# A change to a kernel

A Trainium2 kernel in raw Bass. Each change is traced through the code before it is run; then its result is given, and at the end why.

## The inputs

From the reference program:

~~~python
kernel_name = 'mk_gnn_resnorm_d4_gnn_r16_e486f7'
~~~

The reference program's inputs, by name, type and shape:

~~~text
x: float32 [3125, 128]
src: int32 [50000]
dst: int32 [50000]
edge_type_9: int32 [50000]
L0_gnn_init_w1: float32 [3, 128, 256]
L0_gnn_w1: float32 [1, 3, 256, 256]
L0_gnn_root_w1: float32 [2, 3, 128, 256]
L0_gnn_b1: float32 [2, 3, 1, 256]
L0_gnn_init_w2: float32 [3, 256, 128]
L0_gnn_w2: float32 [1, 3, 128, 128]
L0_gnn_root_w2: float32 [2, 3, 256, 128]
L0_gnn_b2: float32 [2, 3, 1, 128]
L0_gnn_gamma1: float32 [256]
L0_gnn_beta1: float32 [256]
L0_gnn_gamma2: float32 [128]
L0_gnn_beta2: float32 [128]
L1_gnn_W: float32 [128, 128]
L1_gnn_b: float32 [128]
L2_gnn_rgcn_weights: float32 [2, 19, 128, 128]
L2_gnn_rgcn_biases: float32 [2, 19, 128]
L3_gnn_W_neigh: float32 [128, 128]
L3_gnn_b_neigh: float32 [128]
L3_gnn_W_self: float32 [128, 128]
L3_gnn_b_self: float32 [128]
~~~

## The kernel

This version passes the check below. Parts that the changes do not touch are left out, as marked.

~~~python
import concourse.bass as bass
from concourse import mybir
from contextlib import ExitStack
F32, BF16, FP16, I32, U16 = (mybir.dt.float32, mybir.dt.bfloat16, mybir.dt.float16, mybir.dt.int32,
                             mybir.dt.uint16)
PE, DVE = mybir.EngineType.PE, mybir.EngineType.DVE
ALU, ACT, AX = mybir.AluOpType, mybir.ActivationFunctionType, mybir.AxisListType
P = 128
N = 3125
E = 50000
D = 128
R = 9
K = 3
HID = 256
EPS = 1e-5
NT = -(-N // P)
NP = NT * P
LAST = N - (NT - 1) * P
# ... lines 19 to 24 stand in the diff
Q4 = C // QUARTERS
S2 = 2 * R
PARTS = 3
# ... lines 28 to 33 stand in the diff
SPANS = -(-NP // SPAN)
WIDE = 448
FIRST_SPANS = 4
HOLD = 8
CUT = FIRST_SPANS * WIDE
EVEN = N + N % 2
# ... lines 40 to 42 left out
ITEMS = 576
SMALL = 2048
COUNTS = (1 << 16) - 1
MIDDLE = N // 2
LOW = 32
TWO = LOW + NT
# ... lines 49 to 57 left out
class Stage(ExitStack):
# ... lines 59 to 61 left out
    def sb(self, name, shape, dt=F32):
        return self.enter_context(self.nc.sbuf_tensor(f"{name}_{self.tag}", shape, dt))
    def psum(self, name, shape, dt=F32):
        return self.enter_context(self.nc.psum_tensor(f"{name}_{self.tag}", shape, dt))
    def sems(self, *names):
        sems = [self.nc.alloc_semaphore(f"{n}_{self.tag}") for n in names]
        self.callback(self.give_back, sems)
        return sems
    def give_back(self, sems):
        for s in sems:
            self.nc.sync.sem_clear(s)
            self.nc.release_semaphore(s)
    def block(self):
        return self.enter_context(self.nc.Block())
def load_stage(nc, k, A):
# ... lines 77 to 83 stand in the diff
            sp.wait_ge(zeroed, 1)
# ... lines 85 to 90 stand in the diff
            for i, name in enumerate(("src", "dst", "edge_type_9")):
                act.dma_start(k.edges[0:EP, i, :], A[name].rearrange("(p c) -> p c", p=EP)).then_inc(loaded, 16)
            act.wait_ge(cleared, 1)
            act.wait_ge(identified, 1)
            for first in (0, LOW):
                here = slice(first, first + NT)
                nc.scalar.copy(k.row_of[here, :, :], k.ident16[here, here, None].to_broadcast([NT, NT, P]))
        @block.vector
        def _(dve):
            done = 0
            def then(inst):
                nonlocal done
                done += 1
                inst.then_inc(step, 1)
                dve.wait_ge(step, done)
            nc.vector.memset(k.xcur[:, :, :], 0.0).then_inc(zeroed, 1)
            nc.vector.memset(k.row_of[:, :, :], 0.0).then_inc(cleared, 1)
# ... lines 108 to 115 left out
            dve.wait_ge(made, 1)
# ... lines 117 to 121 left out
            dve.wait_ge(identified, 1)
            then(nc.vector.tensor_scalar(mark[:, :], k.ident[:, :], BIG, None, ALU.mult))
            nc.vector.tensor_tensor(k.triangle[:, :], before[:, :], mark[:, :], ALU.add)
        @block.gpsimd
        def _(gp):
            nc.gpsimd.iota(k.diff[:, :], [[1, P]], base=0, channel_multiplier=-1,
                           allow_small_or_imprecise_dtypes=True).then_inc(made, 1)
# ... lines 129 to 140 stand in the diff
    B = J
    with Stage(nc, f"rank{o.key}") as c:
        sb = c.sb
        ps = c.psum("ps", [P, 8, 512])
        ints = sb("ints", [P, 4, W], I32)
        tile_of = sb("tile_of", [P, W], FP16)
# ... lines 147 to 149 left out
        base = sb("base", [TWO, W])
# ... lines 151 to 156 left out
        after = sb("chunk_is_after_tile", [NT, C], BF16)
        best = sb("best", [P, 2, W], F32)
        pos = sb("pos", [P, W], F32)
        filled = sb("slot_is_filled", [P, W], F32)
        step, hot, totaled, sized, begun, based, ended, filled_in, higher, listed = c.sems(
            "step", "hot", "totaled", "sized", "begun", "based", "ended", "filled_in", "higher", "listed")
        edged, preceded = c.sems("edged", "preceded")
        if not o.key:
            dinvT = sb("dinv_turned", [NT, P])
            flipped, kept, grouped, evicted = c.sems("flipped", "kept", "grouped", "evicted")
# ... lines 167 to 169 left out
        block = c.block()
        def tiles_from_edges(e, then):
            then(nc.vector.tensor_single_scalar(ints[e, 0, :], k.edges[e, o.key, :], 7, ALU.arith_shift_right))
            then(nc.vector.tensor_copy(tile_of[e, :], ints[e, 0, :]))
        def codes_from_edges(e, then):
# ... lines 175 to 184 stand in the diff
            then(nc.vector.scalar_tensor_tensor(pos[e, :], ints[e, 0, :], -64.0, filled[e, :], ALU.add, ALU.mult))
            then(nc.vector.tensor_scalar(tile_of[e, :], pos[e, :], 64.0, None, ALU.add))
        def codes_from_list(e, then):
# ... lines 188 to 199 stand in the diff
            def _(sp):
                sp.dma_start(by_src.rearrange("(t p) f -> p t f", p=P),
                             k.xcur[:, None, 0:R, :].rearrange("p o r f -> p o (r f)").to_broadcast([P, NT, R * D])
                             ).then_inc(k.filled, 16)
        @block.vector
        def _(dve):
            done = 0
            def then(inst):
                nonlocal done
                done += 1
                inst.then_inc(step, 1)
                dve.wait_ge(step, done)
# ... lines 212 to 226 left out
            nc.vector.tensor_copy(size[:, 3:4], upto[:, W - 1:W]).then_inc(edged, 1)
# ... lines 228 to 235 left out
            nc.vector.scalar_tensor_tensor(size[:, 0:1], sizei[:, 4:5], 1.0, sizei[:, 3:4], ALU.add,
                                           ALU.subtract).then_inc(sized, 1)
# ... lines 238 to 247 left out
            nc.vector.tensor_scalar(after[:, :], k.iota[0:NT, 0:C], size[0:NT, 1:2], None, ALU.is_ge).then_inc(ended, 1)
            for b in range(NT):
                dve.wait_ge(filled_in, b + 1)
                place = ps[e, 3 + b % B, 0:W]
                if b < 2:
                    nc.vector.tensor_copy(best[e, b, :], place).then_inc(higher, 1)
                else:
                    dve.wait_ge(higher, b - 1)
                    nc.vector.tensor_tensor(best[e, b % 2, :], best[e, b % 2, :], place, ALU.max).then_inc(higher, 1)
# ... lines 257 to 266 left out
                    nc.vector.tensor_scalar_min(o.chunk_of[:, :], o.chunk_of[:, :], float(CHUNKS - 1))
            dve.wait_ge(higher, NT)
            then(nc.vector.tensor_tensor(pos[e, :], best[e, 0, :], best[e, 1, :], ALU.max))
            then(nc.vector.tensor_scalar(ints[e, 0, :], pos[e, :], -BIG, None, ALU.add))
            nc.vector.tensor_single_scalar(ints[e, 1, :], ints[e, 0, :], P - 1, ALU.bitwise_and)
# ... lines 272 to 278 stand in the diff
            nc.vector.tensor_copy(o.chunk_in[e, :], ints[e, 2, :])
        @block.scalar
        def _(act):
            if not o.key:
                act.wait_ge(flipped, 1)
                nc.scalar.copy(dinvT[:, :], ps[0:NT, 1, 0:P]).then_inc(kept, 1)
                for g in range(2 * FOURS):
                    tiles = four(g)
                    act.wait_ge(grouped, g + 1)
                    to = k.xT if g < FOURS else k.dinv_row
                    nc.scalar.copy(to[:, tiles.start * P:tiles.stop * P], ps[:, 3 + g % B, 0:len(tiles) * P]).then_inc(evicted, 1)
        @block.tensor
        def _(pe):
            def rows_turned(groups):
                for g in groups if not o.key else ():
                    if g >= B:
                        pe.wait_ge(evicted, g - B + 1)
                    for v, t in enumerate(four(g)):
                        place = ps[:, 3 + g % B, v * P:v * P + P]
# ... lines 298 to 322 left out
            for b in range(NT):
                place = ps[0:ROWS, 3 + b % B, 0:W]
# ... lines 325 to 327 left out
                nc.tensor.matmul(place, k.row_of[:, b, 0:ROWS], parts[:, :], start=False, stop=True).then_inc(filled_in, 1)
                if b == 1:
                    pe.wait_ge(ended, 1)
                    nc.tensor.matmul(ps[:, 1, 0:NT], k.ones_f[:, :], diag[:, :], start=True, stop=True)
                    nc.tensor.matmul(ps[:, 0, 0:C], shared[0:NT, 0:1].to_broadcast([NT, P]), after[:, :], start=True, stop=True)
                    for h in range(QUARTERS):
                        nc.tensor.matmul(ps[0:Q4, 1, LOW + h:LOW + h + 1], after[:, h * Q4:h * Q4 + Q4], shared[0:NT, 0:1],
# ... lines 335 to 415 stand in the diff
            codes = c.sb("codes", [P, C])
            codei = c.sb("codei", [P, 3, C], I32)
            filled = c.sb("filled", [P, C])
            digits = c.sb("digits", [P, 2, C])
            turned = c.sb("digits_turned", [Q4, 2, QUARTERS, P], FP16)
            pick = c.sb("pick", [Q4, QUARTERS, EC], FP16)
            whole = c.sb("row_codes", [P, EC])
# ... lines 423 to 425 left out
            closed, step, copied, flipped, evicted, picked, joined = c.sems(
# ... lines 427 to 429 left out
            def _(pe):
# ... lines 431 to 434 left out
                pe.wait_ge(copied, 1)
# ... lines 436 to 447 left out
            def _(act):
                for n in (0, 1):
                    act.wait_ge(flipped, n + 1)
                    nc.scalar.copy(turned[:, n, :, :].rearrange("p h f -> p (h f)"), ps_turn[:, n, :]).then_inc(evicted, 1)
            @block.vector
            def _(dve):
                for h in range(QUARTERS):
                    last_pick = nc.vector.tensor_scalar(pick[:, h, :], k.iota16[0:Q4, 0:EC], o.chunk_at[:, h:h + 1], None,
# ... lines 456 to 463 stand in the diff
                    done += 1
                    inst.then_inc(step, 1)
# ... lines 466 to 474 stand in the diff
                then(nc.vector.scalar_tensor_tensor(codes[:, :], codei[:, 1, :], 1.0, filled[:, :], ALU.add, ALU.mult))
                nc.vector.tensor_scalar(o.local[:, :], codes[:, :], -1.0, None, ALU.add)
                dve.wait_ge(joined, 1)
                then(nc.vector.tensor_scalar(wholei[:, 0, :], ps_row[:, 1, 0:EC], -1.0, 0.0, ALU.add, ALU.max))
                nc.vector.tensor_scalar(whole[:, :], ps_row[:, 0, 0:EC], float(MIDDLE), float(R), ALU.add, ALU.mult)
# ... lines 480 to 485 left out
def degree_stage(nc, k):
    with Stage(nc, "degree") as c:
# ... lines 488 to 490 left out
        step, rooted, rooting = c.sems("step", "rooted", "rooting")
        block = c.block()
        @block.vector
        def _(dve):
            nc.vector.tensor_reduce(deg[:, :], k.count[:, :, R:S2], AX.X, ALU.add).then_inc(step, 1)
            dve.wait_ge(step, 1)
# ... lines 497 to 501 left out
            nc.vector.reciprocal(k.inv_root_degree[:, :], roots[:, 0, :]).then_inc(step, 1)
            nc.vector.tensor_copy(k.root_degree[:, :], roots[:, 0, :])
            dve.wait_ge(step, 2)
            nc.vector.tensor_tensor(k.dinv[:, :], k.inv_root_degree[:, :], has[:, :], ALU.mult)
        @block.scalar
        def _(act):
            act.wait_ge(rooting, 1)
            nc.scalar.activation(roots[:, :, :], roots[:, :, :], ACT.Sqrt).then_inc(rooted, 1)
# ... lines 510 to 516 left out
    order = [r + R * inv for r in range(R) for inv in (0, 1)]
    then(nc.vector.tensor_copy(k.factor[:, :, order[-1]], half[:, :, order[-1]]))
    yield
    for s, after in zip(order[-2::-1], order[:0:-1]):
# ... lines 521 to 536 left out
def typed_tables_stage(nc, k, tag, xT, tables, got, acc):
    M = R // PARTS
    W = PARTS * D
# ... lines 540 to 543 left out
    with Stage(nc, tag) as c:
        rows = c.sb("rows", [P, J, R * D])
        ps = c.psum("ps", [P, J, 512])
        ps_own = c.psum("ps_own", [P, OWN, 512])
        stored = c.sems(*(f"stored{j}" for j in range(J)))
        multiplied, drained, own_multiplied, own_biased, own_scaled, tiled = c.sems(
            "multiplied", "drained", "own_multiplied", "own_biased", "own_scaled", "tiled")
        block = c.block()
# ... lines 552 to 557 left out
        def _(gp):
            def gather(n):
                nc.gpsimd.indirect_dma_start(
                    got[:, n, :], None, tables[0].rearrange("n (r f) -> (n r) f", f=D),
                    bass.IndirectOffsetOnAxis(ap=k.orders[0].row[:, n:n + 1], axis=0)).then_inc(
# ... lines 563 to 566 left out
            for n in range(U):
                gp.wait_ge(tiled, (needs[n] & COUNTS))
# ... lines 569 to 571 left out
            gp.wait_ge(tiled, NT)
# ... lines 573 to 618 left out
        def _(act):
            for t in range(NT):
                act.wait_ge(stored[t % J], 16 * (t // J + 1))
                nc.scalar.sem_inc(tiled, 1)
        @block.sync
        def _(sp):
            sp.wait_ge(k.filled, 16)
            for v in range(TILES):
                order, t = divmod(v, NT)
                sp.wait_ge(drained, M * v + M)
                sp.dma_start(tables[order][t * P:t * P + P, :], rows[:, v % J, :]).then_inc(stored[v % J], 16)
            for j in range(J):
                sp.wait_ge(stored[j], 16 * (TILES // J))
def batch_norm_stage(nc, k, tag, h, blocks, gamma, beta, totals):
    with Stage(nc, tag) as c:
# ... lines 634 to 638 left out
        loaded, step, centred, rooted, scaled, done_act = c.sems(
            "loaded", "step", "centred", "rooted", "scaled", "done_act")
        block = c.block()
        @block.sync
        def _(sp):
            with nc.allow_non_contiguous_dma(reason="one value per partition"):
                for n, a in enumerate((gamma, beta)):
                    sp.dma_start(params[:, n, :], a.rearrange("(b p) -> p b", p=P)).then_inc(loaded, 16)
# ... lines 647 to 649 left out
            def then(inst):
                nonlocal done
                done += 1
                inst.then_inc(step, 1)
                dve.wait_ge(step, done)
# ... lines 655 to 678 left out
def feature_stage(nc, k, tag, out, terms, bias, first_loads=(), loads=()):
    W = 400
    PARTS = NP // W
    B = out.shape[1]
    with Stage(nc, tag) as c:
        ps = c.psum("ps", [P, 8, 512])
        multiplied, drained, loaded, loaded_too = c.sems("multiplied", "drained", "loaded", "loaded_too")
        block = c.block()
        @block.sync
        def _(sp):
            with nc.allow_non_contiguous_dma(reason="weights and biases, small"):
                for to, source in first_loads:
                    sp.dma_start(to, source).then_inc(loaded, 16)
                for to, source in loads:
                    sp.dma_start(to, source).then_inc(loaded_too, 16)
            if loads:
                sp.wait_ge(loaded_too, 16 * len(loads))
# ... lines 696 to 708 left out
        def _(act):
            if first_loads:
                act.wait_ge(loaded, 16 * len(first_loads))
            for b in range(B):
                for n in range(PARTS):
                    act.wait_ge(multiplied, b * PARTS + n + 1)
                    nc.scalar.activation(out[:, b, n * W:n * W + W], ps[:, n, 0:W], ACT.Relu,
                                         bias=bias[:, b:b + 1]).then_inc(drained, 1)
def load_weights_stage(nc, k, tag, loads):
    with Stage(nc, tag) as c:
        (loaded,) = c.sems("loaded")
        block = c.block()
        @block.sync
        def _(sp):
            with nc.allow_non_contiguous_dma(reason="weights and biases, small"):
                for to, source in loads:
                    sp.dma_start(to, source).then_inc(loaded, 16)
            if loads:
                sp.wait_ge(loaded, 16 * len(loads))
# ... lines 728 to 735 left out
        ps = c.psum("ps", [P, J, 512])
        ready, made, multiplied, copied = c.sems("ready", "made", "multiplied", "copied")
        block = c.block()
        @block.vector
        def _(dve):
            nc.vector.memset(ones[:, :], 1.0).then_inc(ready, 1)
            for n, (column, _) in enumerate(pairs):
                with dve.Fori(0, TURNS) as i:
                    for j in range(J):
                        dve.wait_ge(multiplied, i * J + j + 1 + n * NT)
                        nc.vector.tensor_scalar(diag[:, j, :], k.ident[:, :], column[:, bass.ds(i * J + j, 1)],
                                                None, ALU.mult).then_inc(made, 1)
        @block.tensor
        def _(pe):
            nc.tensor.sem_inc(multiplied, J)
            pe.wait_ge(ready, 1)
            for n in range(len(pairs)):
                with pe.Fori(0, TURNS) as i:
                    for j in range(J):
                        pe.wait_ge(made, i * J + j + 1 + n * NT)
                        pe.wait_ge(copied, i * J + j + 1 + n * NT)
                        nc.tensor.matmul(ps[:, j, 0:P], ones[:, :], diag[:, j, :], start=True,
                                         stop=True).then_inc(multiplied, 1)
        @block.scalar
        def _(act):
            nc.scalar.sem_inc(copied, J)
            for n, (_, row) in enumerate(pairs):
                with act.Fori(0, TURNS) as i:
                    for j in range(J):
                        act.wait_ge(multiplied, i * J + j + 1 + J + n * NT)
                        nc.scalar.nop(nofuse=True)
                        nc.scalar.copy(row[:, bass.ds((i * J + j) * P, P)], ps[:, j, 0:P]).then_inc(copied, 1)
# ... lines 768 to 770 left out
        sb = c.sb
        filled = sb("filled", [P, C])
        top = sb("top", [P, C], I32)
        span_of = sb("span_of", [P, C], BF16)
        other = sb("other_f", [P, C])
# ... lines 776 to 789 left out
        at = sb("at", [P, ITEMS])
# ... lines 791 to 800 left out
        before = sb("is_before", [P, P], BF16)
# ... lines 802 to 804 left out
        place = sb("node_place", [P, NT, 2], BF16)
# ... lines 806 to 810 left out
        ps = c.psum("ps", [P, 8, 512])
        ready, counted, cloned, placed, lane_turned, reached, lined = c.sems(
            "ready", "counted", "cloned", "placed", "lane_turned", "reached", "lined")
        step, numbered, spanned, compared, weighed, taken, summed, spread, flipped, moved, picked, laid = c.sems(
            "step", "numbered", "spanned", "compared", "weighed", "taken", "summed", "spread", "flipped", "moved",
            "picked", "laid")
        block = c.block()
        @block.gpsimd
        def _(gp):
            nc.gpsimd.iota(after_iota[:, :], [[1, P]], base=1, channel_multiplier=0,
                           allow_small_or_imprecise_dtypes=True)
            nc.gpsimd.iota(at[:, :], [[1, ITEMS]], base=0, channel_multiplier=0,
                           allow_small_or_imprecise_dtypes=True)
            nc.gpsimd.iota(q.steps[:, :, :], [[1, P], [0, 2]], base=0, channel_multiplier=0,
                           allow_small_or_imprecise_dtypes=True)
            nc.gpsimd.iota(q.wide[:, :], [[1, SPAN]], base=0, channel_multiplier=0,
                           allow_small_or_imprecise_dtypes=True).then_inc(numbered, 1)
# ... lines 828 to 864 left out
        def _(act):
            act.wait_ge(flipped, 1)
            for n, less in enumerate((MIDDLE, 0)):
                last = nc.scalar.activation(turned[:, n, :, :].rearrange("p h f -> p (h f)"), ps[0:Q4, 4 + n, :], ACT.Copy,
                                            bias=float(-less))
            last.then_inc(moved, 1)
# ... lines 871 to 873 left out
            def then(inst):
                nonlocal done
                done += 1
                inst.then_inc(step, 1)
                dve.wait_ge(step, done)
# ... lines 879 to 971 left out
def pair_counts_stage(nc, k, q, exact, halves):
    V = Q_LEAD
    with Stage(nc, "pairs") as c:
        source = c.sb("source_one_hot", [P, 2, V // 2, P, 2], FP16)
        target = c.sb("target_one_hot", [P, V, SPAN], FP16)
        whole = c.sb("whole", [P, 2, NP], U16)
        zero = c.sb("zero_f", [P, SPAN])
        zero16 = c.sb("zero16", [1, SPAN], FP16)
        ps = c.psum("ps", [P, SPANS * SPAN])
        zeroed, made, multiplied, freed, taken, stored0, stored1 = c.sems(
            "zeroed", "made", "multiplied", "freed", "taken", "stored0", "stored1")
# ... lines 983 to 985 left out
        block = c.block()
# ... lines 987 to 1045 left out
        def _(gp):
            for i in range(NT):
                gp.wait_ge(taken, (i + 1) * SPANS)
                gp.dma_start(halves[i * P:i * P + P, :], whole[:, i % 2, :]).then_inc(kept[i % 2], 16)
        @block.sync
        def _(sp):
            for i in range(NT):
                sp.wait_ge(taken, (i + 1) * SPANS)
                sp.dma_start(exact[i * P:i * P + P, :], whole[:, i % 2, :]).then_inc(stored[i % 2], 16)
            for n in (0, 1):
                sp.wait_ge(stored[n], 16 * len(range(n, NT, 2)))
                sp.wait_ge(kept[n], 16 * len(range(n, NT, 2)))
# ... lines 1058 to 1063 left out
        q.steps = c.sb("steps", [P, P, 2], FP16)
# ... lines 1065 to 1071 left out
    def __init__(self, nc, k, c, ps, mean_at, var_at, spread_at, addend=None, out=None, ready_at=None):
        self.nc, self.k, self.ps, self.addend, self.out = nc, k, ps, addend, out
# ... lines 1074 to 1078 left out
        self.rows = c.sb("rows", [P, NT, D]) if out is not None else None
# ... lines 1080 to 1179 left out
def dense_stage(nc, k, tag, pairs, passes, scale, finish, rows=None, own=None, loops=False, loads=(), beside=None,
# ... lines 1181 to 1186 left out
    HALVES = 2
    CLONED = 9
    with Stage(nc, tag) as c:
# ... lines 1190 to 1194 left out
        whole = c.sb("whole", [P, 2, P])
        top = c.sb("top", [P, 2, P])
        ps = c.psum("ps", [P, 8, SPAN])
        streamed = c.sems(*(f"streamed{j}" for j in range(RING)))
        tabled, headed, upper, split, raised, raised_too, used_first, used, summed, evacuated, step, loaded = c.sems(
            "tabled", "headed", "upper", "split", "raised", "raised_too", "used_first", "used", "summed", "evacuated",
            "step", "loaded")
# ... lines 1202 to 1214 left out
        moved, fetched_before = k.rows_moved * NT, k.rows_moved
        k.rows_moved += M
        block = c.block()
# ... lines 1218 to 1272 left out
        def _(pe):
# ... lines 1274 to 1300 left out
            for n in range(TOTAL):
# ... lines 1302 to 1308 left out
                def add_loops():
                    here = slice(t * P, min(t * P + P, EVEN))
                    edges = [here.start, *(g * WIDE for g in range(SPANS) if here.start < g * WIDE < here.stop), here.stop]
                    for part in range(HALVES):
                        for first, end in zip(edges, edges[1:]):
                            g, at = divmod(first, WIDE)
# ... lines 1315 to 1350 left out
        def _(act):
# ... lines 1352 to 1355 left out
            def head(m):
# ... lines 1357 to 1360 left out
                nc.scalar.activation(whole[:, m % 2, :], value(m), ACT.Copy,
                                     scale=1.0 if scale is None else scale[:, m % NT:m % NT + 1]).then_inc(headed, 1)
# ... lines 1363 to 1374 left out
        def _(dve):
            done = 0
            def then(inst):
                nonlocal done
                done += 1
                inst.then_inc(step, 1)
                dve.wait_ge(step, done)
# ... lines 1382 to 1393 left out
            def split_tile(m):
                high, low = (parts[:, m % HOLD, part * P:part * P + P] for part in range(HALVES))
                if m >= HOLD:
                    wait_used(dve, m - HOLD)
                    dve.wait_ge(kept[(moved + m) % HOLD], 16 * ((moved + m) // HOLD))
# ... lines 1399 to 1407 left out
                nc.vector.tensor_tensor(low.bitcast(F32R), whole[:, m % 2, :], top[:, m % 2, :],
                                        ALU.subtract).then_inc(split, 1)
            for n in range(TOTAL):
# ... lines 1411 to 1414 left out
                if exact is not None and n == CLONED - 4:
                    dve.wait_ge(k.cloned, 32)
                    nc.vector.tensor_tensor(clone_rest[:, :], clone_whole[:, :], clone_half[:, :],
                                            ALU.subtract).then_inc(clone_made, 1)
# ... lines 1419 to 1427 left out
            if loads_first:
                dve.wait_ge(loaded, 16 * len(loads))
# ... lines 1430 to 1438 left out
def setup(nc, c):
    k = Chip()
    def sb(name, shape, dt=F32):
        return c.enter_context(nc.sbuf_tensor(name, shape, dt))
    k.xT = sb("xT", [P, NP])
    k.iota = sb("iota", [P, C])
# ... lines 1445 to 1454 left out
    k.inv_root_degree = sb("inv_root_degree", [P, NT])
    k.dinv_loop = sb("dinv_loop", [P, NT])
    k.wide_row = sb("wide_row", [P, NP])
    k.clone_node = sb("clone_node", [P, 1], I32)
    k.need = sb("tiles_needed", [P, U], I32)
# ... lines 1460 to 1465 stand in the diff
    k.cloned = nc.alloc_semaphore("clone_rows_fetched")
    k.gcn_w = sb("gcn_w", [P, D])
    k.gcn_bias = sb("gcn_bias", [P, 1])
    k.kept = [nc.alloc_semaphore(f"half_counts_kept{n}") for n in (0, 1)]
    k.orders = []
    k.local = sb("local", [P, 2 * C])
    k.type = sb("type", [P, 2 * C])
    for key in (0, 1):
        mine = slice(key * C, key * C + C)
        o = Chip()
        o.key = key
# ... lines 1477 to 1479 left out
        o.local = k.local[:, mine]
        o.other = sb(f"other{key}", [P, C], I32)
        o.type = k.type[:, mine]
        o.ends = sb(f"ends{key}", [P, NT], I32)
        o.tile_of_chunk = sb(f"tile_of_chunk{key}", [P, C], I32)
        k.orders.append(o)
    return k
# ... lines 1487 to 1496 stand in the diff
        job.end_stage()
SLOTS = 2
OCTET = U // 2
STEPS = C // U
TURN = 4
# ... lines 1502 to 1518 left out
def ring_lists(nc, k, tile_of, place_of, then):
# ... lines 1520 to 1531 left out
    for n, o in enumerate(k.orders):
        nc.vector.tensor_scalar(o.ends[:, :], o.ends[:, :], float(n * C + U), None, ALU.add)
        ring = k.ring[:, n * STEPS:(n + 1) * STEPS, :]
# ... lines 1535 to 1537 left out
        def steps(values):
# ... lines 1539 to 1557 left out
def typed_sum_stage(nc, k, tag, tables, got, acc, find, loads=()):
# ... lines 1559 to 1563 left out
    with Stage(nc, tag) as c:
# ... lines 1565 to 1570 left out
        ps = c.psum("ps", [P, 2 * SPAN])
# ... lines 1572 to 1578 left out
        (shown, zeroed, opened, heated, selected, multiplied, freed, taken, flipped, copied, found, closed, landed) = c.sems(
            "shown", "zeroed", "opened", "heated", "selected", "multiplied", "freed", "taken", "flipped", "copied", "found",
            "closed", "landed")
        (loaded,) = c.sems("loaded")
        block = c.block()
        @block.sync
        def _(sp):
            for to, source in loads:
                sp.dma_start(to, source).then_inc(loaded, 16)
            for n in range(INSTANCES):
                if members(n):
                    k.arrivals[n % GROUPS] += members(n)
                    sp.wait_ge(arrived[n % GROUPS], 16 * k.arrivals[n % GROUPS])
                nc.sync.sem_inc(landed, 1)
            if loads:
                sp.wait_ge(loaded, 16 * len(loads))
# ... lines 1595 to 1599 left out
        def _(gp):
            for n in range(EARLY, TOTAL * U):
# ... lines 1602 to 1607 left out
                if n % Q == 0 and n >= PLACES:
                    last, g = n + Q - PLACES, (n - PLACES) // GROUP
                    gp.wait_ge(multiplied, named[g] if g < NAMED else min(last + SHARED, (last // C + 1) * C) + U)
# ... lines 1611 to 1618 left out
        def _(pe):
# ... lines 1620 to 1623 left out
            def look(parity, half, v, tile):
                at = (half * OCTET + v) * PARTS * R
# ... lines 1626 to 1649 left out
            def step(i, at):
                s, parity = i * TURN + at, at % 2
# ... lines 1652 to 1657 left out
                for u in range(U):
# ... lines 1659 to 1685 left out
                    slot, place = (nc.s_assert_within(value, 0, top, skip_runtime_bounds_check_because="made by masks")
# ... lines 1687 to 1690 left out
            rows = got[:, :, :].rearrange("p n f -> p (n f)")
# ... lines 1692 to 1821 left out
def arma_layers(nc, k, A, dram):
    G = HID // P
    S = K * G
# ... lines 1825 to 1882 left out
def mean_stage(nc, k, tag, outT, terms, bias, target, totals):
    with Stage(nc, tag) as c:
        ps = c.psum("ps", [P, 8, 512])
        B = target.shape[1]
        third = c.sb("third", [P, K * B])
        ready, multiplied, added, relued, summed = c.sems("ready", "multiplied", "added", "relued", "summed")
        block = c.block()
# ... lines 1890 to 1925 left out
        def _(act):
            act.wait_ge(ready, 1)
            for n in range(G8 * K * B):
# ... lines 1929 to 1931 left out
                nc.scalar.activation(outT[:, s, nodes], outT[:, s, nodes], ACT.Relu, bias=third[:, s:s + 1],
                                     scale=1.0 / K, accum_out=totals[:, s % B, s // B, g:g + 1]).then_inc(relued, 1)
                if g == G8 - 1:
                    nc.scalar.activation(outT[:, s, N:NP], outT[:, s, N:NP], ACT.Relu, bias=third[:, s:s + 1],
                                         scale=1.0 / K).then_inc(relued, 1)
# ... lines 1937 to 1962 left out
def turn_back_stage(nc, k, tag, acc, target, function):
    FOURS = -(-NT // 4)
    with Stage(nc, tag) as c:
        ps = c.psum("ps", [P, FOURS, 512])
        (turned,) = c.sems("turned")
        block = c.block()
        @block.tensor
        def _(pe):
            for t in range(NT):
                last = nc.tensor.transpose(ps[:, t // 4, t % 4 * P:t % 4 * P + P], acc[:, t, :], k.ident[:, :])
                if t % 4 == 3 or t == NT - 1:
                    last.then_inc(turned, 1)
        @block.scalar
        def _(act):
            for g in range(FOURS):
                here = slice(g * 4 * P, min(g * 4 * P + 4 * P, NP))
                act.wait_ge(turned, g + 1)
                nc.scalar.activation(target[:, here], ps[:, g, 0:here.stop - here.start], function)
# ... lines 1981 to 1992 left out
def neighbour_layer(nc, k, A, dram, out):
    xT = k.xT[:, :]
    with Stage(nc, "neighbour") as c:
        wT = c.sb("wT", [P, 2, D])
        bias = k.near_bias
        with Stage(nc, "neighbour_turn") as d:
            ps = d.psum("ps", [P, 2, 512])
            (turned,) = d.sems("turned")
            block = d.block()
            @block.tensor
            def _(pe):
                for n in (0, 1):
                    last = nc.tensor.transpose(ps[:, n, 0:D], k.near_w[:, n, :], k.ident[:, :])
                last.then_inc(turned, 1)
            @block.vector
            def _(dve):
                nc.vector.tensor_tensor(bias[:, 0:1], bias[:, 0:1], bias[:, 1:2], ALU.add)
                dve.wait_ge(turned, 1)
                nc.vector.tensor_copy(wT[:, :, :], ps[:, :, 0:D])
# ... lines 2012 to 2016 left out
def gnn_kernel(nc, A, out):
    dram = {name: nc.dram_tensor(name, (rows, width), dt, kind="Internal").ap()
            for name, rows, width, dt in (
                ("arma1", NP, K * HID, F32), ("by_src", NP, R * D, F32), ("by_dst", NP, R * D, F32),
                ("exact", NP, NP, U16), ("rows", NP, 2 * P, F32), ("pairs", NP, NP, FP16), ("loop", NP, 1, F32))}
# ... lines 2022 to 2027 stand in the diff
            with Stage(nc, "graph") as g:
# ... lines 2029 to 2034 stand in the diff
                    k.triangle = sorts.sb("triangle", [P, P], BF16)
                    k.triangle_f = sorts.sb("triangle_f", [NT, TWO])
                    k.spot = sorts.sb("spot", [P, NT - 1 + TWO], BF16)
                    k.row_of = sorts.sb("row_of_tile", [P, NT, P], BF16)
                    k.part_of = sorts.sb("part_of", [Q4, QUARTERS])
                    with Stage(nc, "lists") as h:
                        k.edges = h.sb("edges", [P, 3, EC], I32)
# ... lines 2042 to 2049 left out
            k.ring = late.sb("ring", [P, 2 * STEPS, RING_ROW], I32)
# ... lines 2051 to 2079 left out
~~~

## The check

Each version is built for the chip and then run in the instruction-level simulator with its race detector on. The run must end, and the outputs must be finite and agree with the reference within bounds. A version can fail by a data race, a semaphore race, a deadlock, NaN or inf, wrong values, a read of memory that it has not written, or a refusal by the build. The simulator fills memory that was never written with NaN and refuses most reads of bytes that still belong to an earlier tile.

## Change 1, to the kernel above

~~~diff
--- before.py
+++ after.py
@@ -19,6 +19,7 @@
 EP = 125
 EC = E // EP
 U = 16
+BY_PE = (12, 10)
 C = -(-(E // P + NT + 1) // U) * U
 CHUNKS = -(-E // P)
 QUARTERS = 4
@@ -28,6 +29,8 @@
 J = 5
 TURNS = NT // J
 TURNS_OF_CHUNKS = C // U
+ROOM = P * C
+WAYS = 4
 LAG = 2
 LEAD = 8
 SPAN = 512
@@ -77,7 +80,8 @@
     with Stage(nc, "load") as c:
         before = c.sb("is_before", [P, P])
         mark = c.sb("mark", [P, P])
-        loaded, zeroed, made, identified, cleared, step = c.sems("loaded", "zeroed", "made", "identified", "cleared", "step")
+        loaded, zeroed, made, identified, cleared, step, blanked = c.sems(
+            "loaded", "zeroed", "made", "identified", "cleared", "step", "blanked")
         block = c.block()
         @block.sync
         def _(sp):
@@ -85,6 +89,10 @@
             sp.dma_start(k.xcur[:, 0:NT - 1, :],
                          A["x"][0:(NT - 1) * P, :].rearrange("(t p) f -> p t f", p=P)).then_inc(loaded, 16)
             sp.dma_start(k.xcur[0:LAST, NT - 1, :], A["x"][(NT - 1) * P:N, :]).then_inc(loaded, 16)
+            sp.wait_ge(blanked, 1)
+            for rows in k.scattered_rows:
+                sp.dma_start(rows[0:ROOM, :].rearrange("(p r c) a -> p r (c a)", p=P, r=QUARTERS),
+                             k.zeros[:, None, :].to_broadcast([P, QUARTERS, 2 * Q4])).then_inc(k.blank, 16)
             sp.wait_ge(loaded, 16 * 5)
         @block.scalar
         def _(act):
@@ -129,12 +137,17 @@
             gp.wait_ge(made, 1)
             nc.gpsimd.tensor_scalar(k.ident[:, :].bitcast(F32R), k.diff[:, :], 0.0, None, ALU.is_equal)
             nc.gpsimd.tensor_scalar(k.ident16[:, :], k.diff[:, :], 0.0, None, ALU.is_equal).then_inc(identified, 1)
+            nc.gpsimd.memset(k.zeros[:, :], 0.0).then_inc(blanked, 1)
             nc.gpsimd.iota(k.iota[:, :], [[1, C]], base=0, channel_multiplier=0,
                            allow_small_or_imprecise_dtypes=True)
             nc.gpsimd.iota(k.iota16[:, :], [[1, C]], base=0, channel_multiplier=0,
                            allow_small_or_imprecise_dtypes=True)
             nc.gpsimd.iota(k.steps[:, :, :], [[1, C], [0, 2]], base=0, channel_multiplier=0,
                            allow_small_or_imprecise_dtypes=True)
+            nc.gpsimd.iota(k.spare_row[:, :], [[0, 1]], base=ROOM, channel_multiplier=1,
+                           allow_small_or_imprecise_dtypes=True)
+            nc.gpsimd.iota(k.to_row[:, :], [[0, C]], base=ROOM, channel_multiplier=1)
+            nc.gpsimd.memset(k.record[:, :, :], 0.0)
 def rank_stage(nc, k, o, by_src):
     ROWS, W = (EP, EC) if o.key else (P, C)
     l = k.orders[1]
@@ -175,10 +188,9 @@
             then(nc.vector.tensor_single_scalar(ints[e, 1, :], k.edges[e, o.key, :], P - 1, ALU.bitwise_and))
             nc.vector.tensor_copy(o.local_in[e, :], ints[e, 1, :])
             nc.vector.scalar_tensor_tensor(o.group_in[e, :], tile_of[e, :], float(R), k.edges[e, 2, :], ALU.mult, ALU.add)
-            nc.vector.tensor_scalar(o.high_in[e, :], k.edges[e, 0, :], float(-MIDDLE), None, ALU.add)
-            nc.vector.tensor_scalar(o.high_scale[e, :], k.edges[e, 0, :], float(-MIDDLE), None, ALU.add)
+            nc.vector.tensor_scalar(o.high[e, :], k.edges[e, 0, :], float(-MIDDLE), None, ALU.add)
             then(nc.vector.scalar_tensor_tensor(pos[e, :], k.edges[e, 2, :], float(P), ints[e, 1, :], ALU.mult, ALU.add))
-            nc.vector.tensor_scalar(o.low_in[e, :], pos[e, :], 1.0, None, ALU.add)
+            nc.vector.tensor_scalar(o.low[e, :], pos[e, :], 1.0, None, ALU.add)
         def tiles_from_list(e, then):
             nc.vector.tensor_scalar(filled[e, :], l.local[e, :], 0.0, None, ALU.is_ge)
             then(nc.vector.tensor_single_scalar(ints[e, 0, :], l.other[e, :], 7, ALU.arith_shift_right))
@@ -188,12 +200,10 @@
             then(nc.vector.tensor_single_scalar(ints[e, 1, :], l.other[e, :], P - 1, ALU.bitwise_and))
             nc.vector.scalar_tensor_tensor(o.group_in[e, :], tile_of[e, :], float(R), l.type[e, :], ALU.mult, ALU.add)
             nc.vector.scalar_tensor_tensor(pos[e, :], l.type[e, :], float(P), ints[e, 1, :], ALU.mult, ALU.add)
-            then(nc.vector.scalar_tensor_tensor(o.high_scale[e, :], l.tile_of_chunk[e, :], float(P), l.local[e, :],
-                                                ALU.mult, ALU.add))
-            nc.vector.tensor_scalar(o.low_in[e, :], pos[e, :], 1.0, None, ALU.add)
-            then(nc.vector.tensor_scalar(o.high_in[e, :], o.high_scale[e, :], float(-MIDDLE), None, ALU.add))
+            nc.vector.scalar_tensor_tensor(o.high[e, :], l.tile_of_chunk[e, :], float(P), l.local[e, :], ALU.mult, ALU.add)
+            nc.vector.tensor_scalar(o.low[e, :], pos[e, :], 1.0, None, ALU.add)
             then(nc.vector.scalar_tensor_tensor(pos[e, :], ints[e, 1, :], 1.0, filled[e, :], ALU.add, ALU.mult))
-            nc.vector.tensor_scalar(o.high_scale[e, :], o.high_scale[e, :], float(-MIDDLE), None, ALU.add)
+            nc.vector.tensor_scalar(o.high[e, :], o.high[e, :], float(-MIDDLE), None, ALU.add)
             nc.vector.tensor_scalar(o.local_in[e, :], pos[e, :], -1.0, None, ALU.add)
         if o.key:
             @block.sync
@@ -272,7 +282,12 @@
             then(nc.vector.tensor_single_scalar(ints[e, 2, :], ints[e, 0, :], 7, ALU.arith_shift_right))
             if o.key:
                 nc.vector.tensor_copy(o.slot_in[e, :], ints[e, 1, :])
+                nc.vector.scalar_tensor_tensor(k.to_row[e, 0:W], ints[e, 1, :], float(C), ints[e, 2, :], ALU.mult, ALU.add)
             else:
+                then(nc.vector.scalar_tensor_tensor(best[e, 0, :], ints[e, 1, :], float(C), ints[e, 2, :], ALU.mult, ALU.add))
+                then(nc.vector.scalar_tensor_tensor(best[e, 1, :], best[e, 0, :], k.spare_row[e, :], filled[e, :],
+                                                    ALU.subtract, ALU.mult))
+                nc.vector.tensor_scalar(k.to_row[e, 0:W], best[e, 1, :], k.spare_row[e, :], None, ALU.add)
                 then(nc.vector.tensor_scalar(pos[e, :], ints[e, 1, :], 1.0, None, ALU.add))
                 then(nc.vector.tensor_tensor(pos[e, :], pos[e, :], filled[e, :], ALU.mult))
                 nc.vector.tensor_scalar(o.slot_in[e, :], pos[e, :], -1.0, None, ALU.add)
@@ -335,81 +350,97 @@
                                          start=True, stop=True)
                     nc.tensor.matmul(ps[:, 2, 0:C], k.ones16[:, :], after[:, :], start=True, stop=True).then_inc(listed, 1)
 class Permute:
-    WEIGHED = U // 2
+    PAIR = sum(BY_PE)
     G = NT * R
     def __init__(self, nc, c, k, o):
         self.rows, self.columns = (EP, EC) if o.key else (P, C)
         self.nc, self.k, self.o = nc, k, o
         self.ps = c.psum("ps", [P, 3, 512])
         self.chunk, self.place, self.high, self.low, self.local, self.group = (
-            c.sb(f"{name}_one_hot", [P, 2, U // 2, w, 2], FP16)
-            for name, w in (("chunk", C), ("place", P), ("high", P), ("low", P), ("local", P), ("group", self.G)))
+            c.sb(f"{name}_one_hot", [P, 2, n // 2, w, 2], FP16)
+            for name, n, w in (("chunk", BY_PE[0], C), ("place", BY_PE[0], P), ("high", BY_PE[0], P), ("low", BY_PE[0], P),
+                               ("local", U, P), ("group", U, self.G)))
+        self.back = c.sb("scattered_back", [P, C, 2])
+        (self.returned,) = c.sems("returned")
         self.placed, self.made, self.weighted, self.moved = c.sems("placed", "made", "weighted", "moved")
     def turns(self, engine, turn):
         whole, rest = divmod(self.columns // U, 2)
         with engine.Fori(0, whole) as i:
             for parity in (0, 1):
-                turn(i * 2 + parity, parity)
+                turn(i, parity)
         if rest:
-            turn(whole * 2, 0)
+            turn(whole, 0)
+    def scattered(self):
+        return [n for n in range(self.columns) if n % U >= BY_PE[n // U % 2]]
     def run_stage(self):
         nc, k, o, e = self.nc, self.k, self.o, slice(0, self.rows)
         with Stage(nc, f"permute{o.key}") as c:
             block = c.block()
             @block.vector
             def _(dve):
-                def turn(i, parity):
-                    def columns(values, w, n=U):
+                def turn(pair, parity):
+                    i, few = pair * 2 + parity, BY_PE[parity]
+                    def columns(values, w, n):
                         return values[e, bass.ds(i * U, n)].rearrange("p (a b) -> p a b", b=2)[:, :, None, :].to_broadcast(
                             [self.rows, n // 2, w, 2])
-                    def compare(target, values, w):
-                        return nc.vector.tensor_tensor(target[e, parity, :, :, :], columns(values, w),
-                                                       k.steps[e, None, 0:w, :].to_broadcast([self.rows, U // 2, w, 2]),
+                    def compare(target, values, w, n):
+                        return nc.vector.tensor_tensor(target[e, parity, 0:n // 2, :, :], columns(values, w, n),
+                                                       k.steps[e, None, 0:w, :].to_broadcast([self.rows, n // 2, w, 2]),
                                                        ALU.is_equal)
                     dve.wait_ge(self.moved, i * U + U)
-                    compare(self.place, o.slot_in, P).then_inc(self.placed, 1)
-                    compare(self.chunk, o.chunk_in, C)
-                    compare(self.local, o.local_in, P)
-                    dve.wait_ge(self.placed, i + 1)
-                    nc.vector.tensor_tensor(self.high[e, parity, 0:self.WEIGHED // 2, :, :],
-                                            self.place[e, parity, 0:self.WEIGHED // 2, :, :],
-                                            columns(o.high_in, P, self.WEIGHED), ALU.mult)
-                    compare(self.group, o.group_in, self.G).then_inc(self.made, 1)
+                    compare(self.place, o.slot_in, P, few).then_inc(self.placed, 1)
+                    compare(self.chunk, o.chunk_in, C, few)
+                    compare(self.local, o.local_in, P, U)
+                    compare(self.group, o.group_in, self.G, U).then_inc(self.made, 1)
                 self.turns(dve, turn)
             @block.scalar
             def _(act):
-                def turn(i, parity):
+                def turn(pair, parity):
+                    i = pair * 2 + parity
                     act.wait_ge(self.placed, i + 1)
                     nc.scalar.nop(nofuse=True)
-                    for u in range(U):
+                    for u in range(BY_PE[parity]):
                         place = self.place[e, parity, u // 2, :, u % 2]
-                        if u >= self.WEIGHED:
-                            nc.scalar.activation(self.high[e, parity, u // 2, :, u % 2], place, ACT.Copy,
-                                                 scale=o.high_scale[e, bass.ds(i * U + u, 1)])
+                        nc.scalar.activation(self.high[e, parity, u // 2, :, u % 2], place, ACT.Copy,
+                                             scale=o.high[e, bass.ds(i * U + u, 1)])
                         nc.scalar.activation(self.low[e, parity, u // 2, :, u % 2], place, ACT.Copy,
-                                             scale=o.low_in[e, bass.ds(i * U + u, 1)]).then_inc(self.weighted, 1)
+                                             scale=o.low[e, bass.ds(i * U + u, 1)]).then_inc(self.weighted, 1)
                 self.turns(act, turn)
             @block.tensor
             def _(pe):
-                def turn(i, parity):
-                    pe.wait_ge(self.made, i + 1)
+                def turn(pair, parity):
+                    pe.wait_ge(self.made, pair * 2 + parity + 1)
                     for u in range(U):
-                        pair, at = divmod(u, 2)
-                        chunk = self.chunk[e, parity, pair, :, at]
-                        if u >= self.WEIGHED:
-                            pe.wait_ge(self.weighted, i * U + u + 1)
-                        nc.tensor.matmul(self.ps[:, 0, 0:C], self.high[e, parity, pair, :, at], chunk, start=False,
-                                         stop=False)
-                        if u < self.WEIGHED:
-                            pe.wait_ge(self.weighted, i * U + u + 1)
-                        nc.tensor.matmul(self.ps[:, 1, 0:C], self.low[e, parity, pair, :, at], chunk, start=False,
-                                         stop=False)
-                        nc.tensor.matmul(self.ps[:, 2, 0:self.G], self.local[e, parity, pair, :, at],
-                                         self.group[e, parity, pair, :, at], start=False, stop=False).then_inc(self.moved, 1)
+                        two, at = divmod(u, 2)
+                        if u < BY_PE[parity]:
+                            chunk = self.chunk[e, parity, two, :, at]
+                            pe.wait_ge(self.weighted, pair * self.PAIR + sum(BY_PE[0:parity]) + u + 1)
+                            nc.tensor.matmul(self.ps[:, 0, 0:C], self.high[e, parity, two, :, at], chunk, start=False,
+                                             stop=False)
+                            nc.tensor.matmul(self.ps[:, 1, 0:C], self.low[e, parity, two, :, at], chunk, start=False,
+                                             stop=False)
+                        nc.tensor.matmul(self.ps[:, 2, 0:self.G], self.local[e, parity, two, :, at],
+                                         self.group[e, parity, two, :, at], start=False, stop=False).then_inc(self.moved, 1)
                 nc.tensor.sem_inc(self.moved, 2 * U)
                 for b, w in ((0, C), (1, C), (2, self.G)):
                     nc.tensor.matmul(self.ps[:, b, 0:w], k.zero16[0:1, 0:P], k.zero16[0:1, 0:w], start=True, stop=False)
                 self.turns(pe, turn)
+            rows = k.scattered_rows[1 - o.key]
+            @block.gpsimd
+            def _(gp):
+                gp.wait_ge(k.blank, 32)
+                for m, n in enumerate(self.scattered()):
+                    nc.gpsimd.indirect_dma_start(
+                        rows, bass.IndirectOffsetOnAxis(ap=k.to_row[:, n:n + 1], axis=0), k.record[:, n, :], None
+                        ).then_inc(k.scattered[m % WAYS], 16)
+            @block.sync
+            def _(sp):
+                for way in range(WAYS):
+                    k.scatters[way] += len(self.scattered()[way::WAYS])
+                    sp.wait_ge(k.scattered[way], 16 * k.scatters[way])
+                sp.dma_start(self.back[:, :, :].rearrange("p c a -> p (c a)"),
+                             rows[0:ROOM, :].rearrange("(p c) a -> p (c a)", p=P)).then_inc(self.returned, 16)
+                sp.wait_ge(self.returned, 16)
     def end_stage(self):
         nc, k, o, ps, G = self.nc, self.k, self.o, self.ps, self.G
         with Stage(nc, f"permute_end{o.key}") as c:
@@ -456,8 +487,10 @@
                                                         ALU.is_equal)
                 last_pick.then_inc(picked, 1)
                 dve.wait_ge(closed, 1)
-                nc.vector.tensor_copy(digits[:, 0, :], ps[:, 0, 0:C])
-                nc.vector.tensor_copy(digits[:, 1, :], ps[:, 1, 0:C]).then_inc(copied, 1)
+                dve.wait_ge(self.returned, 16)
+                for n in (0, 1):
+                    last_sum = nc.vector.tensor_tensor(digits[:, n, :], ps[:, n, 0:C], self.back[:, :, n], ALU.add)
+                last_sum.then_inc(copied, 1)
                 done = 0
                 def then(inst):
                     nonlocal done
@@ -466,9 +499,10 @@
                     dve.wait_ge(step, done)
                 nc.vector.tensor_copy(k.count[:, :, o.first:o.first + R],
                                       ps[:, 2, 0:G].rearrange("p (t r) -> p t r", r=R))
-                then(nc.vector.tensor_scalar(codei[:, 0, :], ps[:, 1, 0:C], -1.0, 0.0, ALU.add, ALU.max))
-                nc.vector.tensor_scalar(filled[:, :], ps[:, 1, 0:C], 0.0, None, ALU.is_gt)
-                nc.vector.tensor_scalar(o.other[:, :], ps[:, 0, 0:C], float(MIDDLE), None, ALU.add)
+                dve.wait_ge(copied, 1)
+                then(nc.vector.tensor_scalar(codei[:, 0, :], digits[:, 1, :], -1.0, 0.0, ALU.add, ALU.max))
+                nc.vector.tensor_scalar(filled[:, :], digits[:, 1, :], 0.0, None, ALU.is_gt)
+                nc.vector.tensor_scalar(o.other[:, :], digits[:, 0, :], float(MIDDLE), None, ALU.add)
                 nc.vector.tensor_single_scalar(codei[:, 2, :], codei[:, 0, :], 7, ALU.arith_shift_right)
                 then(nc.vector.tensor_single_scalar(codei[:, 1, :], codei[:, 0, :], P - 1, ALU.bitwise_and))
                 nc.vector.tensor_copy(o.type[:, :], codei[:, 2, :])
@@ -1460,6 +1494,9 @@
     k.arrived = [nc.alloc_semaphore(f"gathered{u}") for u in range(GROUPS)]
     k.arrivals = [0] * GROUPS
     k.filled = nc.alloc_semaphore("table_filled")
+    k.blank = nc.alloc_semaphore("scattered_rows_are_blank")
+    k.scattered = [nc.alloc_semaphore(f"scattered{way}") for way in range(WAYS)]
+    k.scatters = [0] * WAYS
     k.rows_kept = [nc.alloc_semaphore(f"table_rows_kept{r}") for r in range(HOLD)]
     k.rows_fetched = nc.alloc_semaphore("table_rows_fetched")
     k.rows_moved = 0
@@ -1487,10 +1524,9 @@
 def sort_stage(nc, k, o, by_src):
     with Stage(nc, f"sort{o.key}") as c:
         o.chunk_at = c.sb("chunk_at", [Q4, QUARTERS])
-        o.low_in = c.sb("low_in", [P, EC if o.key else C])
-        o.high_scale = c.sb("high_scale", [P, EC if o.key else C])
-        (o.local_in, o.high_in, o.group_in, o.slot_in, o.chunk_in) = (
-            c.sb(name, [P, EC if o.key else C], FP16) for name in ("local_in", "high_in", "group_in", "slot_in", "chunk_in"))
+        o.high, o.low = (k.record[:, 0:EC if o.key else C, n] for n in (0, 1))
+        (o.local_in, o.group_in, o.slot_in, o.chunk_in) = (
+            c.sb(name, [P, EC if o.key else C], FP16) for name in ("local_in", "group_in", "slot_in", "chunk_in"))
         rank_stage(nc, k, o, by_src)
         job = Permute(nc, c, k, o)
         job.run_stage()
@@ -2022,6 +2058,7 @@
     with ExitStack() as c:
         k = setup(nc, c)
         k.table_rows = dram["rows"]
+        k.scattered_rows = [nc.dram_tensor(f"scattered_rows{n}", (ROOM + P, 2), F32, kind="Internal").ap() for n in (0, 1)]
         k.dinv_row = k.wide_row
         with Stage(nc, "arma") as a:
             k.axT = a.sb("axT", [P, 1, NP])
@@ -2029,6 +2066,10 @@
                 k.xcur = g.sb("xcur", [P, NT, D])
                 with Stage(nc, "sorts") as sorts:
                     k.steps = sorts.sb("steps", [P, C, 2], FP16)
+                    k.record = sorts.sb("record", [P, C, 2])
+                    k.to_row = sorts.sb("to_row", [P, C], I32)
+                    k.spare_row = sorts.sb("spare_row", [P, 1])
+                    k.zeros = sorts.sb("zeros", [P, 2 * Q4])
                     k.zero16 = sorts.sb("zero16", [1, SPAN], FP16)
                     k.ones16 = sorts.sb("ones16", [NT, P], BF16)
                     k.ones_f = sorts.sb("ones_f", [NT, P])
~~~

### Trace

**Step 1. Hunks in order.**
- `BY_PE = (12, 10)`: columns per even/odd turn that stay on TensorE.
- `ROOM = P * C`, `WAYS = 4`: scatter-table size and number of scatter semaphores.
- Load stage: new semaphore `blanked`; two DMAs zero `k.scattered_rows` from `k.zeros`, incrementing `k.blank`. GpSimd also fills `zeros`, `spare_row`, `to_row` and `record`.
- `codes_from_edges`: `o.high` and `o.low` replace `high_in`, `high_scale` and `low_in`.
- `codes_from_list`: same replacement, with two `then` calls removed.
- Rank tail: `k.to_row` is computed, for key 0 through `best` and `filled`.
- `Permute`: smaller one-hot buffers, `back`, `returned`, `PAIR`; the DVE multiply is gone; GpSimd scatters; SP reads back.
- `end_stage`: adds `self.back` to PSUM into `digits`, and reads `digits` afterwards.
- `setup`, `sort_stage`, `gnn_kernel`: new semaphores, views and tensors.

**Step 2. Constants.** NT = 25, EP = 125, EC = 400. E // P + NT + 1 = 416, so C = 416, Q4 = 104, ROOM = 53248. Key 1 has 400 columns: 25 turns, 12 pairs plus one. Key 0 has 416: 26 turns, 13 pairs. PAIR = 22.

**Step 3. Does the blanking cover what is read back?** The destination `rows[0:ROOM, :].rearrange("(p r c) a -> p r (c a)", p=P, r=QUARTERS)` has 53248 / 128 / 4 = 104 rows of 2 values, that is 208 = 2 * Q4, the width of `k.zeros`. `sp.wait_ge(blanked, 1)` follows the memset carrying that increment. Two DMAs bring `k.blank` to 32, and `gp.wait_ge(k.blank, 32)` holds the first scatter until both have landed. The read-back covers `rows[0:ROOM]` only, so the unblanked spare rows are never read. This place is sound.

**Step 4. Are the scatter rows right?** For key 1 a row is slot * 416 + chunk, at most 127 * 416 + 415 = 53247, exact in fp32. The read-back `"(p c) a -> p (c a)"` gives partition = slot and column = chunk, the layout of `ps[:, 0, 0:C]`. Partitions 125 to 127 keep the iota value ROOM + p, and `k.record` was zeroed there. For key 0, (row - spare) * filled + spare gives the row where filled is 1 and the spare row where it is 0. Indices within one DMA are distinct, as each partition has its own spare row.

**Step 5. Scatter counts.** Key 1: 13 even turns * 4 + 12 odd turns * 6 = 124, or 31 per way. Key 0: 13 * 4 + 13 * 6 = 130, or 33, 33, 32, 32. SP waits for 16 * 31 = 496 per way, later 16 * 64 or 16 * 63. Each wait asks for the sum of all increments issued so far, so no partial mixture of DMAs can meet it. The next sort's writes of `record` and `to_row` follow those waits.

**Step 6. Do scatters overlap one another?** In key 1 every one of the 124 DMAs has indices ROOM + 125 to ROOM + 127 in its last three partitions. Scatter m = 0 (n = 12) and m = 1 (n = 13) both write row 53373, and no wait stands between them; the loop only issues. The Trainium skill's DMA page says that two DMAs through one engine or queue are not ordered in their writes, and only the completion semaphore orders them. These are unordered write-write pairs in DRAM. The values are never read, so results do not suffer, but the accesses are a race if the detector follows indirect destinations.

**Step 7. Permute handshakes.** DVE waits `moved` at i * 16 + 16, with PE's initial 32: turn 0 needs 16, turn 1 needs 32, turn 2 needs 48, which is turn 0's 16 matmuls. PE still increments `moved` once per u, 16 per turn. ACT increments `weighted` 12 or 10 times. PE waits pair * 22 + (0 or 12) + u + 1: turn 0 from 1 to 12, turn 1 from 13 to 22, turn 2 from 23, last key 1 turn (pair 12) up to 276 = 12 * 22 + 12. They agree. PE reads `chunk` after `made`, whose instruction follows the `chunk` compare on DVE. The removed multiply took its own wait on `placed` with it; ACT keeps its own. These counts close.

**Step 8. End stage.** `digits` is written by two DVE adds, each with one PSUM input and one SBUF input, which the Trainium skill's PSUM page allows. `dve.wait_ge(self.returned, 16)` orders `back`. `dve.wait_ge(copied, 1)` stands before the first DVE read of `digits`, closing that dependency.

**Step 9. `codes_from_list`, instruction by instruction.** The question is whether each value is waited for before its read, now that two `then` calls are gone. The order is:
1. `then(... ints[e, 1, :] ...)`: waited for.
2. `group_in`: no increment.
3. `nc.vector.scalar_tensor_tensor(pos[e, :], l.type[e, :], float(P), ints[e, 1, :], ...)`: writes `pos`, no increment, no wait.
4. `nc.vector.scalar_tensor_tensor(o.high[e, :], l.tile_of_chunk[e, :], ...)`: formerly wrapped in `then`, now bare.
5. `nc.vector.tensor_scalar(o.low[e, :], pos[e, :], 1.0, None, ALU.add)`: reads `pos`.

Between 3 and 5 no `dve.wait_ge(step, ...)` remains. Before the change the `then` around `high_scale` stood exactly there. The Trainium skill's VectorE page says the pipeline drain does not make a same-engine read-after-write safe. It measured one intervening DVE op as removing the stale read, which is what instruction 4 provides, so silicon might return good data. That is no ordering by semaphore, however, and a race detector judges by ordering.

**Step 10. The other rewritten reads there.** `o.high` is rewritten in place after `then(... pos ... filled ...)`, whose wait on a later DVE completion covers instruction 4. In `codes_from_edges` the `low` read follows `then(... pos ...)`, so that twin is safe. In the rank tail both `best` steps are wrapped in `then` before their reads. The only unguarded new read on DVE is `pos` into `o.low`. The call site of `codes_from_list` is left out; its name and use of `l = k.orders[1]` place it in the key 0 sort.

**Step 11. Weighing.** Key 1 should finish with correct numbers, though its scatters write shared spare rows unordered (possible detection). The key 0 sort then reads `pos` with no wait after its write, present on every schedule. Both are unordered accesses to the same memory. The forecast is a data race, most surely on `pos` in `codes_from_list`.

Verdict before the run: it fails with a data race (chance of passing: 11 in 100).

### Result

The version failed with a data race.

~~~text
RaceCondition: Single-core race (core 0)
WRITE(scattered_rows0) without proper synchronization with prior op WRITE(scattered_rows0) that updates scattered0 to 16, but this WRITE only waited on scattered0 >= 0. Both are SDMA packets (numbered per (queue, engine) ring, over the whole run, in the order their producers registered them): prior is packet #0 on SWDGE queue 0 (qPoolDynamic) engine 15; current is packet #1 on SWDGE queue 0 (qPoolDynamic) engine 15: same ring (engine 15), but no packet from #0 up to (not including) #1 carries DMB or WB, and a bit on the later packet itself orders nothing before it. Remedy: DMB or WB on the ear [cut]
Prior Instruction I-1140 :  PL DMACopy out=[dt.float32@scattered_rows0_set:[[2, 53376], [1, 2]]] in=[dt.float32@record_sorts_set+24:[[832, 128], [1, 2]], dt.int32@to_row_sorts_set+12:[[416, 128], [1, 1]], R[Pool_last_index_1138]] queue=qPoolDynamic mode=Copy oob_is_err=True cce_op=AluOpType.bypass single_packet=False ant_dge_precooked=False  update:S[scattered0]+=16
Current Instruction I-1143 :  PL DMACopy out=[dt.float32@scattered_rows0_set:[[2, 53376], [1, 2]]] in=[dt.float32@record_sorts_set+26:[[832, 128], [1, 2]], dt.int32@to_row_sorts_set+13:[[416, 128], [1, 1]], R[Pool_last_index_1141]] queue=qPoolDynamic mode=Copy oob_is_err=True cce_op=AluOpType.bypass single_packet=False ant_dge_precooked=False  update:S[scattered1]+=16
~~~

## Trying a fix

Step 6 found it: I-1140 (`to_row` column 12, `scattered0`) and I-1143 (column 13, `scattered1`) share spare rows; engine 15 fits partitions 125 to 127. The message is cut. Distinct spare rows per column keep `WAYS`; key 0 needs them too. Step 9's bare `pos` read gets its wait back.

~~~diff
--- before.py
+++ after.py
@@ -145,7 +145,7 @@
             nc.gpsimd.iota(k.steps[:, :, :], [[1, C], [0, 2]], base=0, channel_multiplier=0,
                            allow_small_or_imprecise_dtypes=True)
-            nc.gpsimd.iota(k.spare_row[:, :], [[0, 1]], base=ROOM, channel_multiplier=1,
+            nc.gpsimd.iota(k.spare_row[:, :], [[0, 1]], base=ROOM, channel_multiplier=C,
                            allow_small_or_imprecise_dtypes=True)
-            nc.gpsimd.iota(k.to_row[:, :], [[0, C]], base=ROOM, channel_multiplier=1)
+            nc.gpsimd.iota(k.to_row[:, :], [[1, C]], base=ROOM, channel_multiplier=C)
             nc.gpsimd.memset(k.record[:, :, :], 0.0)
 def rank_stage(nc, k, o, by_src):
@@ -201,5 +201,6 @@
             nc.vector.scalar_tensor_tensor(o.group_in[e, :], tile_of[e, :], float(R), l.type[e, :], ALU.mult, ALU.add)
             nc.vector.scalar_tensor_tensor(pos[e, :], l.type[e, :], float(P), ints[e, 1, :], ALU.mult, ALU.add)
-            nc.vector.scalar_tensor_tensor(o.high[e, :], l.tile_of_chunk[e, :], float(P), l.local[e, :], ALU.mult, ALU.add)
+            then(nc.vector.scalar_tensor_tensor(o.high[e, :], l.tile_of_chunk[e, :], float(P), l.local[e, :],
+                                                ALU.mult, ALU.add))
             nc.vector.tensor_scalar(o.low[e, :], pos[e, :], 1.0, None, ALU.add)
             then(nc.vector.scalar_tensor_tensor(pos[e, :], ints[e, 1, :], 1.0, filled[e, :], ALU.add, ALU.mult))
@@ -286,7 +287,9 @@
             else:
                 then(nc.vector.scalar_tensor_tensor(best[e, 0, :], ints[e, 1, :], float(C), ints[e, 2, :], ALU.mult, ALU.add))
-                then(nc.vector.scalar_tensor_tensor(best[e, 1, :], best[e, 0, :], k.spare_row[e, :], filled[e, :],
+                then(nc.vector.tensor_tensor(best[e, 1, :], best[e, 0, :], k.iota[e, 0:W], ALU.subtract))
+                then(nc.vector.scalar_tensor_tensor(best[e, 0, :], best[e, 1, :], k.spare_row[e, :], filled[e, :],
                                                     ALU.subtract, ALU.mult))
-                nc.vector.tensor_scalar(k.to_row[e, 0:W], best[e, 1, :], k.spare_row[e, :], None, ALU.add)
+                nc.vector.scalar_tensor_tensor(k.to_row[e, 0:W], best[e, 0, :], k.spare_row[e, :], k.iota[e, 0:W],
+                                               ALU.add, ALU.add)
                 then(nc.vector.tensor_scalar(pos[e, :], ints[e, 1, :], 1.0, None, ALU.add))
                 then(nc.vector.tensor_tensor(pos[e, :], pos[e, :], filled[e, :], ALU.mult))
@@ -2059,5 +2062,5 @@
         k = setup(nc, c)
         k.table_rows = dram["rows"]
-        k.scattered_rows = [nc.dram_tensor(f"scattered_rows{n}", (ROOM + P, 2), F32, kind="Internal").ap() for n in (0, 1)]
+        k.scattered_rows = [nc.dram_tensor(f"scattered_rows{n}", (2 * ROOM, 2), F32, kind="Internal").ap() for n in (0, 1)]
         k.dinv_row = k.wide_row
         with Stage(nc, "arma") as a:
~~~

Spare row ROOM + p * C + n is unique for every partition and column, and at most 106495, inside 2 * ROOM and exact in fp32. Filled rows are unchanged, so no two scatters should share bytes. No SBUF is added. The main risk is a detector that takes the whole table as each scatter's output; engine 15 alone in the message speaks against that. A hidden fault in the key 0 sort is the lesser risk. Chance of passing: 77 in 100.

The patched version failed with a data race.

~~~text
RaceCondition: Single-core race (core 0)
WRITE(pos_rank0) without proper synchronization with prior op READ(pos_rank0) which is DVE instruction #271, but this WRITE is only synchronized with DVE instructions through #270.
Prior Instruction I-1697 : DVE TensorScalarPtr wait:S[step_rank0]>=5 out=[dt.float32@record_sorts_set+1:[[832, 128], [2, 416]]] in=[dt.float32@pos_rank0_set:[[416, 128], [1, 416]], 1] op0=AluOpType.add reverse0=False op1=AluOpType.bypass reverse1=False apply_transpose=False is_tensor_scalar_addr=False is_scalar_tensor_tensor=False is_tensor_tensor_scan=False negate_second_output=False 
[cut]
~~~

### A second try, on top of the first

The scatter race no longer shows: the run now reaches the key 0 sort, where a second fault that it hid appears. The first patch gave the write of `pos` before `o.low` its wait but left the read unguarded. I-1697, DVE instruction #271, is the `o.low` instruction in `codes_from_list`: it reads `pos_rank0`, adds 1.0 and writes `record`. The message is cut before the current instruction, but the next printed line is `then(nc.vector.scalar_tensor_tensor(pos[e, :], ints[e, 1, :], ...))`, which overwrites `pos`. Only #270, the wrapped `o.high`, has been waited for. Change 1 dropped the `then` around `high_in` that stood between the two. The read needs a completed wait before that write; wrapping `o.low` itself supplies it. The other new reuse, of `best` in the rank tail, has its waits.

~~~diff
--- before.py
+++ after.py
@@ -203,5 +203,5 @@
             then(nc.vector.scalar_tensor_tensor(o.high[e, :], l.tile_of_chunk[e, :], float(P), l.local[e, :],
                                                 ALU.mult, ALU.add))
-            nc.vector.tensor_scalar(o.low[e, :], pos[e, :], 1.0, None, ALU.add)
+            then(nc.vector.tensor_scalar(o.low[e, :], pos[e, :], 1.0, None, ALU.add))
             then(nc.vector.scalar_tensor_tensor(pos[e, :], ints[e, 1, :], 1.0, filled[e, :], ALU.add, ALU.mult))
             nc.vector.tensor_scalar(o.high[e, :], o.high[e, :], float(-MIDDLE), None, ALU.add)
~~~

The wait inside `then` covers #271 before `pos` is written again, so this pair is ordered. `then` counts its own increments, so no fixed total shifts. The key 1 sort ran without a report, which vouches for the shared permute handshakes and read-back. What stays untried is the key 0 tail with the new spare-row arithmetic, its scatters from 416 columns, and the stages after the sorts; their printed reads and rewrites appear ordered. Chance of passing: 85 in 100.

The patched version passed the check.

The run confirms that per-column spare rows and the wrapped `o.low` satisfy the checker and the reference; the patched version was not run on a chip. The scatters stay unordered among themselves, but no two name the same row any more, and the read of `pos` is waited for before the overwrite, so both reported pairs are removed. The cost is a larger DRAM table, one more vector instruction with its own wait, and two waits in `codes_from_list`; `WAYS` and the scatters' overlap stay. No run tested the wait between the write of `pos` and `o.low` alone.

## Why change 1 failed

The rule for the scatters stands in the message and on the Trainium skill's DMA page: packets of one ring are not ordered in their writes unless an earlier one carries a barrier bit; the ordering that a kernel author has is a wait on the completion semaphore. Before the change nothing was scattered, so no row could be named twice.

The second run gives the rule for `pos`: the checker wants the read finished, and waited for, before the same engine overwrites the buffer. Before the change, `then` around `high_scale` covered the write before the read, and `then` around `high_in` covered the read before the next write.

On a chip (not run) only the checker objects to the scatters: the three partitions send zeroed records, and the read-back takes `rows[0:ROOM]`, so no duplicated row is ever read.

The trace in hindsight. Right forecast, but the last step put the wrong cause first. Step 6 holds the one that stopped the run, with the right row 53373, and left it at "if the detector follows indirect destinations"; the result settles that it objects. Step 11 is false at "most surely on `pos` in `codes_from_list`": the reported pair is the scatters of columns 12 and 13, in key 1. Step 11's "Key 1 should finish" is false: the run stopped there.

Recounted and right: 124 and 130 scatters, 496, 276, 53247.

Step 9's missing wait on `pos` is real in the code, but no run shows that the checker reports that write and read. It missed the other half: `o.low` reads `pos`, and the next instruction overwrites it with no wait between. That is the pair the second run reported: the overwriting instruction is cut from the message, but the patch that passed adds only the wait between those two. Step 10 placed the code in key 0 without seeing the call site, which is left out; the name `pos_rank0` bears it out. In the patched version `then` wraps both `o.high` and `o.low`.

To carry over. When it removes a wait, check the read before the next overwrite as well as the write before the read.
